# A change to a kernel

A Trainium2 kernel in raw Bass. Each change is traced through the code before it is run; then its result is given, and at the end why.

## The inputs

From the reference program:

~~~python
kernel_name = 'mk_adaln_d1_jaxref_r8_2f5bc7'
~~~

The reference program's inputs, by name, type and shape:

~~~text
L0_attn_x: float32 [16, 256, 128]
L0_attn_W_DQ: float32 [128, 32]
L0_attn_W_UQ: float32 [32, 128]
L0_attn_W_QR: float32 [32, 64]
L0_attn_W_DKV: float32 [128, 32]
L0_attn_W_UK: float32 [32, 128]
L0_attn_W_UV: float32 [32, 128]
L0_attn_W_KR: float32 [128, 4]
L0_attn_W_O: float32 [128, 128]
L0_ffn_norm_weight: float32 [128]
L0_ffn_router_weight: float32 [8, 128]
L0_ffn_gate_up_weight: float32 [8, 704, 128]
L0_ffn_down_weight: float32 [8, 128, 352]
L0_ffn_residual_alpha: float32 []
L0_c: float32 [16, 128]
L0_wmod: float32 [128, 768]
~~~

## The kernel

This version passes the check below. Parts that the changes do not touch are left out, as marked.

~~~python
import math
import numpy as np
import concourse.bass as bass
from concourse import mybir
from contextlib import ExitStack
B, S, D = 16, 256, 128
P = 128
T = S // P
H, DH, DR, DL = 16, 8, 4, 32
DQK = DH + DR
E, HID = 8, 352
HW = 3 * P
NT = B * T
NTOK = B * S
# ... lines 15 to 17 left out
E_LO = float(np.exp(np.float32(-80.0) * np.float32(SC)))
HG = 8
QR = HG * DQK
# ... lines 21 to 26 stand in the diff
QBLK = NTOK // P + 1
QROWS = QBLK * P
DUMMY = E * QBLK
NBLK = (2 * NTOK) // P + E - 1
PAYW = D + 2
PADID = 1 << 20
C_ID, C_UT, C_ONE, C_MASK, C_TRIG, C_SIGN = 0, 128, 256, 384, 512, 1024
C_IOTA = C_SIGN + NG * QR
C_BASE0 = C_IOTA + E
# ... lines 36 to 38 left out
CW = C_PAD + PAYW
W_A, W_B, W_QA, W_QB, W_K, W_V, W_O, W_R = 0, 128, 256, 448, 640, 832, 960, 1088
W_NW, W_AL, W_CT, WW = 1096, 1097, 1098, 1114
def adaln_kernel(nc, x, consts, wsmall, wmod, gup, down, out):
# ... lines 43 to 51 left out
    with ctx:
        def sb(name, shape, dt=fp32):
            return ctx.enter_context(nc.sbuf_tensor(name, shape, dt))
        def sem(name):
            return ctx.enter_context(nc.semaphore(name))
        cst = sb("cst", [P, CW])
        ws = sb("ws", [P, WW])
        wm = sb("wm", [P, 6 * D])
        xall = sb("xall", [P, NT * D])
# ... lines 61 to 69 left out
        mhalf = sb("mhalf", [P, NT])
        epst = sb("epst", [P, 2 * T])
        scT = sb("scT", [P, B])
        saT = sb("saT", [P, B])
        ca1T = sb("ca1T", [P, B])
        mrow = sb("mrow", [B, 5 * D])
        msgn = sb("msgn", [B, D])
        mabs = sb("mabs", [B, D])
        alpha = sb("alpha", [P, 1])
# ... lines 79 to 85 stand in the diff
        rk = sb("rk", [QR, NG * S])
        stq = sb("stq", [P, 2, H, S], bf16)
        stk = sb("stk", [P, 2, H, S], bf16)
        va = sb("va", [P, 2, T, H * VW])
# ... lines 90 to 92 left out
        at = sb("at", [P, T, H * DH])
# ... lines 94 to 96 left out
        mv2 = sb("mv2", [P, T, 2])
        ve2 = sb("ve2", [P, T])
        rstd2 = sb("rstd2", [P, T])
        t1 = sb("t1", [P, T, D])
        h2 = sb("h2", [P, T, D])
        gbh = sb("gbh", [P, T, D])
        h2Ts = sb("h2Ts", [P, S])
        sqj = sb("sqj", [P, D])
        ss = sb("ss", [P, T])
        ve3 = sb("ve3", [P, T])
        rstd3 = sb("rstd3", [P, T])
        pl = sb("pl", [P, 2, T, 2, PAYW])
        lg = sb("lg", [P, T, E])
        mx = sb("mx", [P, T, 8])
        mi = sb("mi", [P, T, 8], u32)
        mif = sb("mif", [P, T, 2])
        oh = sb("oh", [P, 2, T, 2, E])
        tot = sb("tot", [P, T * E], bf16)
        dif = sb("dif", [P, T])
        ex = sb("ex", [P, 2, T])
# ... lines 117 to 124 left out
        OB, FA, FB, BK = (ctx.enter_context(nc.psum_tensor(n, [P, 512], fp32)) for n in ("OB", "FA", "FB", "BK"))
        ident = cst[:, C_ID:C_ID + P]
        names = """cst_in x_in ws_in wm_in w_in bc_in0 bc_in1 modrow_out dummy_out
# ... lines 128 to 133 left out
            ss_ready ve3_ready rstd3_ready pl_ready gbh_ready base_ready lg_done lg_ready mx_ready mi_ready
            mif_ready oh_ready tot_ready dif_ready ex_ready rank_done pos_ready bank_free pd_ready destf_ready
            den_ready q_out k_out dest_ready c0_ready id_ready scat0 scat1""".split()
        s = {n: sem(n) for n in names}
        stq_in, stk_in = [s["stq0"], s["stq1"]], [s["stk0"], s["stk1"]]
        bc_in, scat = [s["bc_in0"], s["bc_in1"]], [s["scat0"], s["scat1"]]
        DMA = 16
        def need(eng, sm, value):
            if isinstance(value, int) and value <= 0:
                return
            eng.wait_ge(sm, value)
# ... lines 145 to 162 stand in the diff
            return b[1] % 2
        def half(b):
            return b[0] + b[1] // 2
        def xtile(b, t=0, n=T):
            if isinstance(b[0], int):
                return slice((num(b) * T + t) * D, (num(b) * T + t + n) * D)
            return bass.ds(b[0] * (2 * T * D) + (b[1] * T + t) * D, n * D)
        def col(b, n=1):
            if isinstance(b[0], int):
                return slice(num(b) * n, num(b) * n + n)
# ... lines 173 to 176 left out
        def _(sp):
            xv = x.rearrange("b (t p) d -> p (b t) d", p=P)
            xs = xall[:, :].rearrange("p (n d) -> p n d", d=D)
            sp.dma_start(ws[:, :], wsmall).then_inc(s["ws_in"], DMA)
# ... lines 181 to 183 left out
            sp.dma_start(cst[:, :], consts).then_inc(s["cst_in"], DMA)
# ... lines 185 to 189 left out
            sp.dma_start(queue[DUMMY * P:(DUMMY + 1) * P, :], cst[:, C_PAD:C_PAD + PAYW]).then_inc(s["dummy_out"], DMA)
            sp.wait_ge(s["modrow_out"], DMA)
            sp.wait_ge(s["z_stack"], 4)
            def load_bc(a):
                need(sp, s["base_ready"], num(a) - 1)
                src = modrow[col(a), 0:4 * D].to_broadcast([P, 4 * D])
                sp.dma_start(bc[:, par(a), :], src).then_inc(bc_in[par(a)], DMA)
            def part_out(parts, dram, arrived, ready, written, f):
                apart(sp)
                for r in ready:
                    need(sp, s[r], num(f) + 1)
                need(sp, s["pv_done"], 4 * num(f) - 7)
                sp.dma_start(dram[par(f)].rearrange("s q n -> q s n"), parts[:, :, :]).then_inc(s[written], DMA)
            def stack(dram, dst, arrived, written, side, f):
                need(sp, s[written], DMA * num(f) + DMA)
                need(sp, s["sc_done"], NPAIR * num(f) - NPAIR)
                for n, combo in enumerate(COMBOS):
# ... lines 207 to 219 stand in the diff
        @block.tensor
        def _(pe):
            mm = nc.tensor.matmul
            pe.wait_ge(s["sil_ready"], 1)
            pe.wait_ge(s["wm_in"], DMA)
            mm(FA[:, 0:B], wm[:, 0:D], scT[:, :], start=True, stop=True)
            mm(FA[:, B:2 * B], wm[:, D:2 * D], scT[:, :], start=True, stop=True)
            mm(FB[0:B, 0:4 * D], scT[:, :], wm[:, 2 * D:6 * D], start=True, stop=True).then_inc(s["mod_done"], 1)
# ... lines 228 to 234 left out
            def scores(a, p):
                if p == 0:
                    need(pe, stq_in[par(a)], (half(a) + 1) * (DMA * NC))
                    need(pe, stk_in[par(a)], (half(a) + 1) * (DMA * NC))
                need(pe, s["exp_done"], NPAIR * num(a) + (p - 1))
                for hh in range(2):
                    h = 2 * p + hh
                    dst = SCB[p % 2][:, hh, :]
                    mm(dst[:, 0:S], stk[0:KST, par(a), h, 0:P], stq[0:KST, par(a), h, 0:S], start=True, stop=True)
                    last = mm(dst[:, S:S + P], stk[0:KST, par(a), h, P:S], stq[0:KST, par(a), h, P:S],
                              start=True, stop=True)
                last.then_inc(s["sc_done"], 1)
            def values(a, g):
                need(pe, s["clip_done"], NPAIR * num(a) + (2 * g + 2))
                if g == 0:
                    need(pe, s["v_ready"], num(a) + 1)
                if g % 2 == 0:
                    need(pe, s["o_ready"], 2 * num(a) + g // 2)
                for kt in range(T):
                    for n in range(4):
                        h = 4 * g + n
                        src = pt[:, (h // 2) % 4, h % 2, 0:S] if kt == 0 else pt[:, (h // 2) % 4, h % 2, S:S + P]
# ... lines 257 to 269 stand in the diff
                    mm(R[:, 2 * E:3 * E], one_bf[:, :], tot[:, 0:E], start=True, stop=False)
                    mm(R[:, 2 * E:3 * E], one_bf[:, :], tot[:, E:2 * E], start=False, stop=True)\
                        .then_inc(s["rank_done"], 1)
                if attn:
                    scores(a, 1)
                if front:
                    need(pe, s["xn_ready"], num(f) + 1)
                    need(pe, s["k1_ready"], num(f))
                    need(pe, s["rk_ready"], num(f))
# ... lines 279 to 284 stand in the diff
                    scores(a, 2)
                if front:
                    need(pe, s["hT_ready"], num(f) + 1)
# ... lines 288 to 296 stand in the diff
                        for g in range(4):
                            last = nc.tensor.transpose((BK, FB)[t][:, g * P:(g + 1) * P],
# ... lines 299 to 306 stand in the diff
                        last = nc.tensor.transpose(BK[:, t * P:(t + 1) * P], at[:, t, :], ident)
# ... lines 308 to 326 stand in the diff
                    need(pe, s["wog_ready"], num(r) + 1)
                    for t in range(T):
                        last = mm(BK[:, S + t * D:S + (t + 1) * D], aTs[:, t * P:(t + 1) * P], wog[:, :],
                                  start=True, stop=True)
                    last.then_inc(s["wo_done"], 1)
                if attn:
# ... lines 333 to 360 stand in the diff
            af = nc.scalar.activation
            act.wait_ge(s["ws_in"], DMA)
            af(scT[:, :], ws[:, W_CT:W_CT + B], ACT.Silu).then_inc(s["sil_ready"], 1)
            act.wait_ge(s["modt_ready"], 1)
            def exps(a, p):
                need(act, s["sc_done"], NPAIR * num(a) + (p + 1))
                need(act, s["pv_done"], 4 * num(a) + (p // 2 - 1))
                af(pt[:, p % 4, :, 0:S + P], SCB[p % 2][:, :, 0:S + P], ACT.Exp, scale=SC)\
                    .then_inc(s["exp_done"], 1)
            def copy_out(a, hf):
                need(act, s["pv_done"], 4 * num(a) + (2 * hf + 2))
# ... lines 372 to 439 stand in the diff
            V = nc.vector
            tt, ts, stt, cp = V.tensor_tensor, V.tensor_scalar, V.scalar_tensor_tensor, V.tensor_copy
            dve.wait_ge(s["mod_done"], 1)
            cp(saT[:, :], FA[:, 0:B])
            ts(ca1T[:, :], FA[:, B:2 * B], 1.0, None, ALU.add).then_inc(s["modt_ready"], 1)
            dve.wait_ge(s["ws_in"], DMA)
            ts(alpha[:, :], ws[:, W_AL:W_AL + 1], -0.5, 2.0, ALU.max, ALU.min).then_inc(s["mod_step"], 1)
            ts(mrow[:, D:2 * D], FB[0:B, 2 * D:3 * D], 1.0, None, ALU.add)
            cp(mrow[:, 2 * D:3 * D], FB[0:B, D:2 * D])
            step = 1
            for src, dst in ((0, 0), (3, 3)):
# ... lines 451 to 453 left out
                ts(mabs[:, :], g_in, -2.0, None, ALU.mult).then_inc(s["mod_step"], 1)
# ... lines 455 to 458 left out
                stt(out=mrow[:, dst * D:(dst + 1) * D], in0=mabs[:, :], scalar=0.5, in1=msgn[:, :],
                    op0=ALU.max, op1=ALU.mult).then_inc(s["mod_step"], 1)
                step += 3
            dve.wait_ge(s["mod_step"], step)
            ts(mrow[:, 4 * D:5 * D], mrow[:, 3 * D:4 * D], alpha[0:B, :], None, ALU.mult).then_inc(s["mrow_ready"], 1)
            dve.wait_ge(s["cst_in"], DMA)
            cp(ut_bf[:, :], cst[:, C_UT:C_UT + P]).then_inc(s["bf_ready"], 1)
            cp(one_bf[:, :], cst[:, C_ONE:C_ONE + P]).then_inc(s["bf_ready"], 1)
            for n in range(4):
                cp(mask4[:, n, :], cst[:, C_MASK:C_MASK + P]).then_inc(s["mask_ready"], 1)
# ... lines 469 to 472 left out
            cp(idf[:, :], cst[:, C_ID0:C_ID0 + 2 * T]).then_inc(s["base_init"], 1)
            dve.wait_ge(s["x_in"], 4 * DMA)
            with dve.Fori(0, NT // 8) as m:
                for n in range(8):
                    V.bn_stats(st6[:, bass.ds(m * 8 + n, 1), :].rearrange("p a b -> p (a b)"),
                               xall[:, bass.ds(m * (8 * D) + n * D, D)]).then_inc(s["st6_ready"], 1)
# ... lines 479 to 481 left out
            tt(tmp1[:, 1, :], st6[:, :, 2], st6[:, :, 5], ALU.add).then_inc(s["stat_step"], 1)
            dve.wait_ge(s["stat_step"], 1)
            ts(mean1[:, :], mean1[:, :], 0.5, None, ALU.mult)
            tt(tmp1[:, 0, :], tmp1[:, 0, :], tmp1[:, 0, :], ALU.mult)
            ts(tmp1[:, 1, :], tmp1[:, 1, :], 1.0 / D, LN_EPS, ALU.mult, ALU.add).then_inc(s["stat_step"], 1)
            dve.wait_ge(s["stat_step"], 2)
            stt(out=tmp1[:, 1, :], in0=tmp1[:, 0, :], scalar=0.25, in1=tmp1[:, 1, :], op0=ALU.mult, op1=ALU.add)\
                .then_inc(s["mv1_ready"], 1)
            dve.wait_ge(s["rstd1_ready"], 1)
            def clip(a, p):
                need(dve, s["exp_done"], NPAIR * num(a) + (p + 1))
                diag = pt[:, p % 4, :, :].rearrange("p h (n c) -> p (h n) c", c=2 * P)[:, :, 0:P]
# ... lines 494 to 514 stand in the diff
                    need(dve, s["ex_ready"], num(q) + 1)
                    need(dve, s["dest_ready"], num(q))
                    ts(den[:, :], ex[:, par(q), :], 1.0, None, ALU.add).then_inc(s["den_ready"], 1)
                    need(dve, s["pos_ready"], num(q) + 1)
                    tt(base[:, :], rank[:, 2 * E:3 * E], base[:, :], ALU.add).then_inc(s["bank_free"], 1)
                    ohq = oh[:, par(q), :, :, :]
                    for t in range(T):
                        last = tt(pd[:, t, :, :], ohq[:, t, :, :],
                                  pos[:, t:t + 1, :].to_broadcast([P, 2, E]), ALU.mult)
# ... lines 524 to 526 left out
                    V.reciprocal(pl[:, par(q), :, 0, D], den[:, :]).then_inc(s["c0_ready"], 1)
                if attn:
                    clip(a, 1)
                if route:
                    need(dve, s["pd_ready"], num(q) + 1)
                    V.tensor_reduce(destf[:, :], pd[:, :, :, :].rearrange("p t k e -> p (t k) e"), AX.X, ALU.add)\
                        .then_inc(s["destf_ready"], 1)
                    need(dve, s["c0_ready"], num(q) + 1)
                    tt(pl[:, par(q), :, 1, D], ex[:, par(q), :], pl[:, par(q), :, 0, D], ALU.mult)
                    cp(pl[:, par(q), :, :, D + 1].bitcast(i32), idf[:, :].rearrange("p (t k) -> p t k", k=2))\
                        .then_inc(s["id_ready"], 1)
                    need(dve, s["destf_ready"], num(q) + 1)
                    cp(dest[:, par(q), :], destf[:, :]).then_inc(s["dest_ready"], 1)
                    need(dve, s["id_ready"], num(q) + 1)
# ... lines 541 to 586 stand in the diff
                    need(dve, s["ve2_ready"], num(r))
# ... lines 588 to 641 stand in the diff
            G = nc.gpsimd
            for st in (stq, stk):
                for par_ in range(2):
                    G.memset(st[64:KST, par_, :, :], 0.0).then_inc(s["z_stack"], 1)
            pool.wait_ge(s["z_stack"], 4)
            G.memset(epst[:, 0:T], LN_EPS)
            G.memset(epst[:, T:2 * T], RMS_EPS)
            G.memset(mhalf[:, :], -0.5).then_inc(s["z_half"], 1)
            G.memset(va[:, :, :, :], 1.0).then_inc(s["z_va"], 1)
# ... lines 651 to 658 stand in the diff
                    G.tensor_tensor(wog[:, :], ws[:, W_O:W_O + D], bc[:, par(r), 0:D], ALU.mult)\
                        .then_inc(s["wog_ready"], 1)
                if route:
                    apart(pool)
                    need(pool, s["dest_ready"], num(q) + 1)
                    need(pool, s["pl_ready"], num(q) + 1)
                    for t in range(T):
                        for k in range(2):
                            G.indirect_dma_start(
# ... lines 668 to 696 stand in the diff
        NE1 = E - 1
        XBUF = 8
# ... lines 699 to 752 left out
        def _(sp):
            sp.wait_ge(s["pad_ready"], 1)
            for e in range(E):
                row = sp.value_load(padi[0:1, e:e + 1], min_val=0, max_val=DUMMY * P - P)
                sp.dma_start(queue[bass.ds(row, P), :], cst[:, C_PAD:C_PAD + PAYW]).then_inc(s["padded"], DMA)
            sp.wait_ge(scat[0], B // 2 * 4 * DMA)
            sp.wait_ge(scat[1], B // 2 * 4 * DMA)
# ... lines 760 to 762 left out
            def load(b):
# ... lines 764 to 766 left out
                sp.dma_start(xb[:, slot(b), :], queue[bass.ds(row, P), :]).then_inc(xb_in[slot(b)], DMA)
# ... lines 768 to 770 left out
            sp.dma_start(gba[:, :, :], gb_rows.to_broadcast([P, B, D])).then_inc(s["gba_in"], DMA)
# ... lines 772 to 791 left out
        def _(pe):
            mm = nc.tensor.matmul
# ... lines 794 to 808 left out
            def step(k, x, g, h, d):
# ... lines 810 to 818 left out
                if x:
# ... lines 820 to 822 left out
                    nc.tensor.transpose(XP[:, 0:P], xb[:, slot(b), 0:D], ident).then_inc(s["xt_done"], 1)
# ... lines 824 to 843 left out
        def _(act):
            af = nc.scalar.activation
            act.wait_ge(s["w_in"], 2 * DMA)
            af(gu[:, :], gu[:, :], ACT.Copy, scale=ws[:, W_NW:W_NW + 1]).then_inc(s["gu_ready"], 1)
            def step(k, x, g, h, d):
                if g:
# ... lines 850 to 852 left out
                    af(sg[:, b[1] % 2, :], GUB[b[1] % 2][:, 0, 0:HID], ACT.Silu).then_inc(s["sg_ready"], 1)
                if h:
                    need(act, s["ht_done"], nb_(k) + 1)
                    need(act, s["y_done"], nb_(k) - 1)
                    af(hTs[:, k[1] % 2, :], HB[k[1] % 2][:, 0:HW], ACT.Copy).then_inc(s["hts_ready"], 1)
            block_steps(act, step)
        @block.vector
        def _(dve):
            V = nc.vector
            tt, ts, stt, cp = V.tensor_tensor, V.tensor_scalar, V.scalar_tensor_tensor, V.tensor_copy
# ... lines 863 to 867 left out
            dve.wait_ge(s["bank_free"], B)
            cp(padi[:, :], base[0:1, :]).then_inc(s["pad_ready"], 1)
# ... lines 870 to 888 left out
            ts(bi[:, 1, :], bf_[:, 1, :], float(P), None, ALU.mult).then_inc(s["table_ready"], 1)
            V.memset(hid[:, :, HID:HW], 0.0).then_inc(s["z_hid"], 1)
            def step(k, x, g, h, d):
                if x:
# ... lines 893 to 895 left out
                    cp(xTs[:, b[1] % 2, :], XP[:, 0:P]).then_inc(s["xts_ready"], 1)
# ... lines 897 to 911 left out
            for n in range(NCH):
                dve.wait_ge(s[f"yin{n}"], 2 * DMA)
                c0, c1 = n * TCH * D, (n + 1) * TCH * D
                tt(ybuf[0][:, c0:c1], ybuf[0][:, c0:c1], ybuf[1][:, c0:c1], ALU.add).then_inc(s["sum1"], 1)
# ... lines 916 to 921 left out
        def _(pool):
            G = nc.gpsimd
# ... lines 924 to 935 left out
            for n in range(NCH):
                pool.wait_ge(s["sum2"], n + 1)
                c0, c1 = n * TCH * D, (n + 1) * TCH * D
                G.tensor_tensor(xall[:, c0:c1], xall[:, c0:c1], ybuf[0][:, c0:c1], ALU.add).then_inc(s["sum3"], 1)
# ... lines 940 to 1020 left out
~~~

## The check

Each version is built for the chip and then run in the instruction-level simulator with its race detector on. The run must end, and the outputs must be finite and agree with the reference within bounds. A version can fail by a data race, a semaphore race, a deadlock, NaN or inf, wrong values, a read of memory that it has not written, or a refusal by the build. The simulator fills memory that was never written with NaN and refuses most reads of bytes that still belong to an earlier tile.

## Change 1, to the kernel above

~~~diff
--- before.py
+++ after.py
@@ -21,6 +21,7 @@
 NG = H // HG
 COMBOS = [(0, 0), (0, 1), (1, 0), (0, 2), (2, 0), (1, 1)]
 NC = len(COMBOS)
+STAGES = (-2, -1, 0, 1, 2, 3)
 KST = 96
 NPAIR = H // 2
 VW = 32
@@ -79,7 +80,7 @@
         bc = sb("bc", [P, 2, 4 * D])
         xn = sb("xn", [P, T * D])
         hT = sb("hT", [P, S])
-        cc = sb("cc", [P, 2 * S])
+        cc = sb("cc", [P, 2, 2 * S])
         qs = sb("qs", [QR, 3, NG * S], bf16)
         ks = sb("ks", [QR, 3, NG * S], bf16)
         rq = sb("rq", [QR, NG * S])
@@ -145,18 +146,17 @@
         def apart(eng):
             eng.wait_ge(s["cst_in"], DMA)
         def schedule(eng, emit):
-            emit(0, -1, True, False, False, False)
-            emit(0, 0, True, True, False, False)
-            emit(0, 1, True, True, True, False)
-            emit(0, 2, True, True, True, True)
-            emit(0, 3, True, True, True, True)
+            def stages(i):
+                return [0 <= i - behind < B for behind in STAGES]
+            for i in range(-2, 4):
+                emit((0, i), *stages(i))
             with eng.Fori(2, 7) as j:
-                emit(j, 0, True, True, True, True)
-                emit(j, 1, True, True, True, True)
-            emit(0, 14, True, True, True, True)
-            emit(0, 15, False, True, True, True)
-            emit(0, 16, False, False, True, True)
-            emit(0, 17, False, False, False, True)
+                emit((j, 0), *stages(4))
+                emit((j, 1), *stages(5))
+            for i in range(14, B + 3):
+                emit((0, i), *stages(i))
+        def batches(i):
+            return [(i[0], i[1] - behind) for behind in STAGES]
         def num(b):
             return 2 * b[0] + b[1]
         def par(b):
@@ -207,13 +207,14 @@
                     sp.dma_start(dst[n * DQK:(n + 1) * DQK, par(f), :, :],
                                  dram[par(f), combo[side]].rearrange("(r h) (g n) -> r (h g) n", h=HG, g=NG))\
                       .then_inc(arrived[par(f)], DMA)
-            def emit(j, c, front, attn, back, route):
-                f, a = (j, c + 1), (j, c)
-                if attn:
-                    load_bc(a)
+            def emit(i, front, vproj, attn, back, norm, route):
+                f, v, a, r, u, q = batches(i)
                 if front:
                     part_out(qs, qdram, stq_in, ("q1_ready", "q2_ready", "q3_ready"), "q_out", f)
                     part_out(ks, kdram, stk_in, ("k1_ready", "k2_ready", "k3_ready"), "k_out", f)
+                if attn:
+                    load_bc(a)
+                if front:
                     stack(qdram, stq, stq_in, "q_out", 0, f)
                     stack(kdram, stk, stk_in, "k_out", 1, f)
             schedule(sp, emit)
@@ -257,13 +258,17 @@
                         last = mm(OB[VW * n:VW * n + VW, (g % 2) * S + kt * P:(g % 2) * S + S],
                                   va[:, par(a), kt, h * VW:(h + 1) * VW], src, start=(kt == 0), stop=(kt == 1))
                 last.then_inc(s["pv_done"], 1)
-            def emit(j, c, front, attn, back, route):
-                f, a, r, q = (j, c + 1), (j, c), (j, c - 1), (j, c - 2)
+            def emit(i, front, vproj, attn, back, norm, route):
+                f, v, a, r, u, q = batches(i)
                 if attn:
                     scores(a, 0)
                 if route:
                     need(pe, s["tot_ready"], num(q) + 1)
-                    R = BK[:, 256:256 + 3 * E]
+                    if attn:
+                        need(pe, s["v_ready"], num(a) + 1)
+                    elif norm:
+                        need(pe, s["x2_ready"], num(u) + 1)
+                    R = FB[:, 0:3 * E]
                     mm(R[:, 0:E], ut_bf[:, :], tot[:, 0:E], start=True, stop=True)
                     mm(R[:, E:2 * E], ut_bf[:, :], tot[:, E:2 * E], start=True, stop=False)
                     mm(R[:, E:2 * E], one_bf[:, :], tot[:, 0:E], start=False, stop=True)
@@ -279,6 +284,11 @@
                     for t in range(T):
                         last = nc.tensor.transpose(FA[:, t * P:(t + 1) * P], xn[:, t * D:(t + 1) * D], ident)
                     last.then_inc(s["xT_done"], 1)
+                if norm:
+                    need(pe, s["h2_ready"], num(u) + 1)
+                    for t in range(T):
+                        last = nc.tensor.transpose(BK[:, t * P:(t + 1) * P], h2[:, t, :], ident)
+                    last.then_inc(s["h2t_done"], 1)
                 if back:
                     values(r, 3)
                 if attn:
@@ -288,9 +298,19 @@
                     mm(FA[:, 0:S], ws[:, W_A:W_A + P], hT[:, :], start=True, stop=True)
                     mm(FA[:, S:2 * S], ws[:, W_B:W_B + P], hT[:, :], start=True, stop=True)\
                         .then_inc(s["ab_done"], 1)
+                if norm:
+                    need(pe, s["h2ts_ready"], num(u) + 1)
+                    for t in range(T):
+                        last = mm(BK[:, S + t * E:S + (t + 1) * E], h2Ts[:, t * P:(t + 1) * P],
+                                  ws[:, W_R:W_R + E], start=True, stop=True)
+                    last.then_inc(s["lg_done"], 1)
+                if attn:
+                    scores(a, 3)
                 if back:
                     need(pe, s["o_ready"], 2 * num(r) + 2)
-                    need(pe, s["bank_free"], num(r))
+                    if norm:
+                        need(pe, s["lg_ready"], num(u) + 1)
+                    need(pe, s["bank_free"], num(u))
                     if attn:
                         need(pe, s["v_ready"], num(a) + 1)
                     for t in range(T):
@@ -299,8 +319,8 @@
                                                        ot[:, g, t * P:(t + 1) * P], ident)
                     last.then_inc(s["ot_done"], 1)
                 if attn:
-                    scores(a, 3)
                     values(a, 0)
+                    scores(a, 4)
                 if back:
                     need(pe, s["norm_done"], num(r) + 1)
                     for t in range(T):
@@ -308,19 +328,9 @@
                     last.then_inc(s["at_done"], 1)
                 if front:
                     need(pe, s["c_ready"], num(f) + 1)
-                    need(pe, s["v_ready"], num(f))
-                    for g in range(NG):
-                        mm(FB[0:QR, g * S:(g + 1) * S], ws[:, W_QA + g * QR:W_QA + (g + 1) * QR], cc[:, 0:S],
-                           start=True, stop=False)
-                        last = mm(FB[0:QR, g * S:(g + 1) * S], ws[:, W_QB + g * QR:W_QB + (g + 1) * QR],
-                                  cc[:, S:2 * S], start=False, stop=True)
-                    last.then_inc(s["q_done"], 1)
-                if attn:
-                    scores(a, 4)
-                if front:
                     for g in range(NG):
                         last = mm(FA[0:QR, g * S:(g + 1) * S], ws[:, W_K + g * QR:W_K + (g + 1) * QR],
-                                  cc[:, S:2 * S], start=True, stop=True)
+                                  cc[:, par(f), S:2 * S], start=True, stop=True)
                     last.then_inc(s["k_done"], 1)
                 if back:
                     need(pe, s["ats_ready"], num(r) + 1)
@@ -333,28 +343,26 @@
                     scores(a, 5)
                     values(a, 1)
                 if front:
-                    need(pe, s["q1_ready"], num(f) + 1)
-                    need(pe, s["rq_ready"], num(f) + 1)
-                    for t in range(T):
-                        last = mm(FB[:, t * P:(t + 1) * P], cc[:, S + t * P:S + (t + 1) * P],
+                    need(pe, s["v_ready"], num(v))
+                    for g in range(NG):
+                        mm(FB[0:QR, g * S:(g + 1) * S], ws[:, W_QA + g * QR:W_QA + (g + 1) * QR],
+                           cc[:, par(f), 0:S], start=True, stop=False)
+                        last = mm(FB[0:QR, g * S:(g + 1) * S], ws[:, W_QB + g * QR:W_QB + (g + 1) * QR],
+                                  cc[:, par(f), S:2 * S], start=False, stop=True)
+                    last.then_inc(s["q_done"], 1)
+                if attn:
+                    scores(a, 6)
+                if attn:
+                    scores(a, 7)
+                    values(a, 2)
+                if vproj:
+                    if front:
+                        need(pe, s["q1_ready"], num(f) + 1)
+                        need(pe, s["rq_ready"], num(f) + 1)
+                    for t in range(T):
+                        last = mm(FB[:, t * P:(t + 1) * P], cc[:, par(v), S + t * P:S + (t + 1) * P],
                                   ws[:, W_V:W_V + P], start=True, stop=True)
                     last.then_inc(s["v_done"], 1)
-                if attn:
-                    scores(a, 6)
-                if back:
-                    need(pe, s["h2_ready"], num(r) + 1)
-                    for t in range(T):
-                        last = nc.tensor.transpose(BK[:, t * P:(t + 1) * P], h2[:, t, :], ident)
-                    last.then_inc(s["h2t_done"], 1)
-                if attn:
-                    scores(a, 7)
-                    values(a, 2)
-                if back:
-                    need(pe, s["h2ts_ready"], num(r) + 1)
-                    for t in range(T):
-                        last = mm(BK[:, S + t * E:S + (t + 1) * E], h2Ts[:, t * P:(t + 1) * P],
-                                  ws[:, W_R:W_R + E], start=True, stop=True)
-                    last.then_inc(s["lg_done"], 1)
             schedule(pe, emit)
         @block.scalar
         def _(act):
@@ -372,68 +380,74 @@
                 need(act, s["ot_done"], num(a))
                 af(ot[:, 2 * hf:2 * hf + 2, :].rearrange("p g n -> p (g n)"), OB[:, :], ACT.Copy)\
                     .then_inc(s["o_ready"], 1)
-            def emit(j, c, front, attn, back, route):
-                f, a, r, q = (j, c + 1), (j, c), (j, c - 1), (j, c - 2)
+            def emit(i, front, vproj, attn, back, norm, route):
+                f, v, a, r, u, q = batches(i)
                 if attn:
                     exps(a, 0)
+                if norm:
+                    need(act, s["h2_ready"], num(u) + 1)
+                    need(act, s["ve3_ready"], num(u))
+                    for t in range(T):
+                        need(act, s["ss_ready"], 2 * num(u) + t)
+                        af(sqj[:, :], h2[:, t, :], ACT.Square, scale=D ** -0.5, accum_out=ss[:, t:t + 1])\
+                            .then_inc(s["ss_ready"], 1)
+                if attn:
                     exps(a, 1)
                 if front:
                     need(act, s["xT_done"], num(f) + 1)
                     need(act, s["ab_done"], num(f))
                     af(hT[:, :], FA[:, 0:S], ACT.Identity, scale=ca1T[:, col(f)], bias=saT[:, col(f)])\
                         .then_inc(s["hT_ready"], 1)
+                if norm:
+                    need(act, s["h2t_done"], num(u) + 1)
+                    need(act, s["lg_done"], num(u))
+                    af(h2Ts[:, :], BK[:, 0:S], ACT.Copy).then_inc(s["h2ts_ready"], 1)
                 if back:
                     copy_out(r, 1)
                 if attn:
                     exps(a, 2)
+                if norm:
+                    need(act, s["rstd3_ready"], num(u) + 1)
+                    need(act, scat[par(u)], half(u) * (DMA * 4))
+                    for t in range(T):
+                        last = af(pl[:, par(u), t, :, 0:D], h2[:, t:t + 1, :].to_broadcast([P, 2, D]), ACT.Copy,
+                                  scale=rstd3[:, t:t + 1])
+                    last.then_inc(s["pl_ready"], 1)
+                if attn:
                     exps(a, 3)
+                    exps(a, 4)
                 if back:
                     need(act, s["at_done"], num(r) + 1)
                     need(act, s["wo_done"], num(r))
                     af(aTs[:, :], BK[:, 0:S], ACT.Copy).then_inc(s["ats_ready"], 1)
                 if front:
+                    need(act, s["k_done"], num(f) + 1)
+                    need(act, s["k_out"], DMA * num(f))
+                    af(ks[:, 0, :], FA[0:QR, :], ACT.Copy).then_inc(s["k1_ready"], 1)
+                if attn:
+                    exps(a, 5)
+                if norm:
+                    need(act, s["dif_ready"], num(u) + 1)
+                    af(ex[:, par(u), :], dif[:, :], ACT.Exp).then_inc(s["ex_ready"], 1)
+                if front:
+                    need(act, s["rk_ready"], num(f) + 1)
+                    af(ks[:, 1, :], rk[:, :], ACT.Copy).then_inc(s["k2_ready"], 1)
                     need(act, s["q_done"], num(f) + 1)
                     need(act, s["q_out"], DMA * num(f))
                     af(qs[:, 0, :], FB[0:QR, :], ACT.Copy).then_inc(s["q1_ready"], 1)
                 if attn:
-                    exps(a, 4)
-                if front:
-                    need(act, s["k_done"], num(f) + 1)
-                    need(act, s["k_out"], DMA * num(f))
-                    af(ks[:, 0, :], FA[0:QR, :], ACT.Copy).then_inc(s["k1_ready"], 1)
-                if attn:
-                    exps(a, 5)
+                    exps(a, 6)
+                    copy_out(a, 0)
                 if front:
                     need(act, s["rq_ready"], num(f) + 1)
                     af(qs[:, 1, :], rq[:, :], ACT.Copy).then_inc(s["q2_ready"], 1)
-                    need(act, s["rk_ready"], num(f) + 1)
-                    af(ks[:, 1, :], rk[:, :], ACT.Copy).then_inc(s["k2_ready"], 1)
-                    need(act, s["v_done"], num(f) + 1)
-                    need(act, s["pv_done"], 4 * num(f) - 4)
-                    af(va[:, par(f), :, :].rearrange("p t (h v) -> p (t h) v", v=VW)[:, :, 0:DH],
+                if attn:
+                    exps(a, 7)
+                if vproj:
+                    need(act, s["v_done"], num(v) + 1)
+                    need(act, s["pv_done"], 4 * num(v) - 4)
+                    af(va[:, par(v), :, :].rearrange("p t (h v) -> p (t h) v", v=VW)[:, :, 0:DH],
                        FB[:, 0:S].rearrange("p (n v) -> p n v", v=DH), ACT.Copy).then_inc(s["v_ready"], 1)
-                if attn:
-                    exps(a, 6)
-                    copy_out(a, 0)
-                if back:
-                    need(act, s["h2t_done"], num(r) + 1)
-                    need(act, s["lg_done"], num(r))
-                    af(h2Ts[:, :], BK[:, 0:S], ACT.Copy).then_inc(s["h2ts_ready"], 1)
-                    need(act, s["ve3_ready"], num(r))
-                    for t in range(T):
-                        need(act, s["ss_ready"], 2 * num(r) + t)
-                        af(sqj[:, :], h2[:, t, :], ACT.Square, scale=D ** -0.5, accum_out=ss[:, t:t + 1]).then_inc(s["ss_ready"], 1)
-                if attn:
-                    exps(a, 7)
-                if back:
-                    need(act, s["rstd3_ready"], num(r) + 1)
-                    need(act, scat[par(r)], half(r) * (DMA * 4))
-                    for t in range(T):
-                        last = af(pl[:, par(r), t, :, 0:D], h2[:, t:t + 1, :].to_broadcast([P, 2, D]), ACT.Copy,
-                                  scale=rstd3[:, t:t + 1])
-                    last.then_inc(s["pl_ready"], 1)
-                    need(act, s["dif_ready"], num(r) + 1)
-                    af(ex[:, par(r), :], dif[:, :], ACT.Exp).then_inc(s["ex_ready"], 1)
             schedule(act, emit)
         @block.vector
         def _(dve):
@@ -494,21 +508,37 @@
                 stt(out=diag, in0=diag, scalar=E_LO, in1=mask4[:, :, :], op0=ALU.max, op1=ALU.min)
                 off = pt[:, p % 4, :, P:2 * P]
                 ts(off, off, E_LO, E_HI, ALU.max, ALU.min).then_inc(s["clip_done"], 1)
-            def emit(j, c, front, attn, back, route):
-                f, a, r, q = (j, c + 1), (j, c), (j, c - 1), (j, c - 2)
+            def emit(i, front, vproj, attn, back, norm, route):
+                f, v, a, r, u, q = batches(i)
+                if norm:
+                    need(dve, s["mv2_ready"], num(u) + 1)
+                    need(dve, bc_in[par(u)], (half(u) + 1) * DMA)
+                    need(dve, s["pl_ready"], num(u))
+                    need(dve, s["gbh_ready"], num(u))
+                    for t in range(T):
+                        last = stt(out=t1[:, t, :], in0=xall[:, xtile(u, t, 1)], scalar=mv2[:, t, 0:1],
+                                   in1=bc[:, par(u), D:2 * D], op0=ALU.subtract, op1=ALU.mult)
+                    last.then_inc(s["t1_ready"], 1)
+                if norm:
+                    need(dve, s["t1_ready"], num(u) + 1)
+                    need(dve, s["rstd2_ready"], num(u) + 1)
+                    for t in range(T):
+                        last = stt(out=h2[:, t, :], in0=t1[:, t, :], scalar=rstd2[:, t:t + 1],
+                                   in1=bc[:, par(u), 2 * D:3 * D], op0=ALU.mult, op1=ALU.add)
+                    last.then_inc(s["h2_ready"], 1)
+                if attn:
+                    clip(a, 0)
                 if front:
                     need(dve, s["xT_done"], num(f))
                     for t in range(T):
-                        cols = slice(num(f) * T + t, num(f) * T + t + 1) if isinstance(j, int) else \
-                            bass.ds(j * (2 * T) + (c + 1) * T + t, 1)
+                        cols = slice(num(f) * T + t, num(f) * T + t + 1) if isinstance(f[0], int) else \
+                            bass.ds(f[0] * (2 * T) + f[1] * T + t, 1)
                         last = ts(xn[:, t * D:(t + 1) * D], xall[:, xtile(f, t, 1)], mean1[:, cols], rstd1[:, cols],
                                   ALU.subtract, ALU.mult)
                     last.then_inc(s["xn_ready"], 1)
-                if attn:
-                    clip(a, 0)
                 if route:
                     need(dve, s["rank_done"], num(q) + 1)
-                    rank = BK[:, 256:256 + 3 * E]
+                    rank = FB[:, 0:3 * E]
                     tt(pos[:, :, :], rank[:, 0:T * E].rearrange("p (t e) -> p t e", e=E),
                        base[:, :].rearrange("p (o e) -> p o e", o=1).to_broadcast([P, T, E]), ALU.add)\
                         .then_inc(s["pos_ready"], 1)
@@ -541,46 +571,87 @@
                     ts(idf[:, :], idf[:, :], float(S), None, ALU.add).then_inc(s["base_init"], 1)
                 if attn:
                     clip(a, 2)
+                if norm:
+                    need(dve, s["lg_done"], num(u) + 1)
+                    need(dve, s["rstd3_ready"], num(u) + 1)
+                    for t in range(T):
+                        last = ts(lg[:, t, :], BK[:, S + t * E:S + (t + 1) * E], rstd3[:, t:t + 1], None, ALU.mult)
+                    last.then_inc(s["lg_ready"], 1)
                 if front:
                     need(dve, s["ab_done"], num(f) + 1)
-                    need(dve, s["v_done"], num(f))
-                    tt(cc[:, :], FA[:, :], cst[:, C_TRIG:C_TRIG + 2 * S], ALU.mult).then_inc(s["c_ready"], 1)
+                    need(dve, s["v_done"], num(f) - 1)
+                    tt(cc[:, par(f), :], FA[:, :], cst[:, C_TRIG:C_TRIG + 2 * S], ALU.mult)\
+                        .then_inc(s["c_ready"], 1)
+                if norm:
+                    apart(dve)
+                    need(dve, s["lg_ready"], num(u) + 1)
+                    for t in range(T):
+                        last = V.max(mx[:, t, :], lg[:, t, :])
+                    last.then_inc(s["mx_ready"], 1)
+                if attn:
+                    clip(a, 3)
                 if back:
                     need(dve, s["ot_done"], num(r) + 1)
                     need(dve, s["at_done"], num(r))
                     for t in range(T):
                         last = V.reciprocal(rden[:, t, :], (BK, FB)[t][:, :].rearrange("p (h v) -> p h v", v=VW)[:, :, DH])
                     last.then_inc(s["rden_ready"], 1)
+                if norm:
+                    apart(dve)
+                    need(dve, s["mx_ready"], num(u) + 1)
+                    for t in range(T):
+                        last = V.max_index(mi[:, t, :], mx[:, t, :], lg[:, t, :])
+                    last.then_inc(s["mi_ready"], 1)
+                    need(dve, s["ex_ready"], num(u))
+                    tt(dif[:, :], mx[:, :, 1], mx[:, :, 0], ALU.subtract).then_inc(s["dif_ready"], 1)
+                if back:
                     need(dve, s["rden_ready"], num(r) + 1)
                     for t in range(T):
                         last = tt(at[:, t, :].rearrange("p (h v) -> p h v", v=DH),
                                   (BK, FB)[t][:, :].rearrange("p (h v) -> p h v", v=VW)[:, :, 0:DH],
                                   rden[:, t, :].rearrange("p (h o) -> p h o", o=1).to_broadcast([P, H, DH]), ALU.mult)
                     last.then_inc(s["norm_done"], 1)
-                if attn:
-                    clip(a, 3)
+                if norm:
+                    need(dve, s["mi_ready"], num(u) + 1)
+                    cp(mif[:, :, :], mi[:, :, 0:2]).then_inc(s["mif_ready"], 1)
+                if attn:
+                    clip(a, 4)
+                if norm:
+                    need(dve, s["mif_ready"], num(u) + 1)
+                    ohr = oh[:, par(u), :, :, :]
+                    for t in range(T):
+                        last = tt(ohr[:, t, :, :],
+                                  cst[:, C_IOTA:C_IOTA + E].rearrange("p (o e) -> p o e", o=1).to_broadcast([P, 2, E]),
+                                  mif[:, t, :].rearrange("p (k o) -> p k o", o=1).to_broadcast([P, 2, E]), ALU.is_equal)
+                    last.then_inc(s["oh_ready"], 1)
+                if front:
+                    need(dve, s["k1_ready"], num(f) + 1)
+                    need(dve, s["k2_ready"], num(f))
+                    need(dve, s["k3_ready"], num(f))
+                    tt(rk[:, :], FA[0:QR, :], ks[:, 0, :], ALU.subtract).then_inc(s["rk_ready"], 1)
+                if attn:
+                    clip(a, 5)
+                if norm:
+                    need(dve, s["oh_ready"], num(u) + 1)
+                    need(dve, s["rank_done"], num(u))
+                    tt(tot[:, :].rearrange("p (t e) -> p t e", e=E), ohr[:, :, 0, :], ohr[:, :, 1, :], ALU.add)\
+                        .then_inc(s["tot_ready"], 1)
+                if back:
+                    need(dve, s["wo_done"], num(r) + 1)
+                    tt(xall[:, xtile(r)], BK[:, S:S + T * D], xall[:, xtile(r)], ALU.add).then_inc(s["x2_ready"], 1)
                 if front:
                     need(dve, s["q1_ready"], num(f) + 1)
                     need(dve, s["q2_ready"], num(f))
                     need(dve, s["q3_ready"], num(f))
                     tt(rq[:, :], FB[0:QR, :], qs[:, 0, :], ALU.subtract).then_inc(s["rq_ready"], 1)
-                if attn:
-                    clip(a, 4)
-                if front:
-                    need(dve, s["k1_ready"], num(f) + 1)
-                    need(dve, s["k2_ready"], num(f))
-                    need(dve, s["k3_ready"], num(f))
-                    tt(rk[:, :], FA[0:QR, :], ks[:, 0, :], ALU.subtract).then_inc(s["rk_ready"], 1)
-                if back:
-                    need(dve, s["wo_done"], num(r) + 1)
-                    tt(xall[:, xtile(r)], BK[:, S:S + T * D], xall[:, xtile(r)], ALU.add).then_inc(s["x2_ready"], 1)
+                if back:
                     apart(dve)
                     need(dve, s["x2_ready"], num(r) + 1)
                     for t in range(T):
                         last = V.bn_stats(st2[:, t, :], xall[:, xtile(r, t, 1)])
                     last.then_inc(s["st2_ready"], 1)
                 if attn:
-                    clip(a, 5)
+                    clip(a, 6)
                 if back:
                     apart(dve)
                     need(dve, s["st2_ready"], num(r) + 1)
@@ -588,54 +659,8 @@
                     for t in range(T):
                         last = V.bn_aggr(mv2[:, t, :], st2[:, t, :])
                     last.then_inc(s["mv2_ready"], 1)
-                    need(dve, s["mv2_ready"], num(r) + 1)
-                    need(dve, bc_in[par(r)], (half(r) + 1) * DMA)
-                    need(dve, s["pl_ready"], num(r))
-                    need(dve, s["gbh_ready"], num(r))
-                    for t in range(T):
-                        last = stt(out=t1[:, t, :], in0=xall[:, xtile(r, t, 1)], scalar=mv2[:, t, 0:1],
-                                   in1=bc[:, par(r), D:2 * D], op0=ALU.subtract, op1=ALU.mult)
-                    last.then_inc(s["t1_ready"], 1)
-                    need(dve, s["t1_ready"], num(r) + 1)
-                    need(dve, s["rstd2_ready"], num(r) + 1)
-                    for t in range(T):
-                        last = stt(out=h2[:, t, :], in0=t1[:, t, :], scalar=rstd2[:, t:t + 1],
-                                   in1=bc[:, par(r), 2 * D:3 * D], op0=ALU.mult, op1=ALU.add)
-                    last.then_inc(s["h2_ready"], 1)
-                if attn:
-                    clip(a, 6)
+                if attn:
                     clip(a, 7)
-                if back:
-                    need(dve, s["lg_done"], num(r) + 1)
-                    need(dve, s["rstd3_ready"], num(r) + 1)
-                    for t in range(T):
-                        last = ts(lg[:, t, :], BK[:, S + t * E:S + (t + 1) * E], rstd3[:, t:t + 1], None, ALU.mult)
-                    last.then_inc(s["lg_ready"], 1)
-                    apart(dve)
-                    need(dve, s["lg_ready"], num(r) + 1)
-                    for t in range(T):
-                        last = V.max(mx[:, t, :], lg[:, t, :])
-                    last.then_inc(s["mx_ready"], 1)
-                    apart(dve)
-                    need(dve, s["mx_ready"], num(r) + 1)
-                    for t in range(T):
-                        last = V.max_index(mi[:, t, :], mx[:, t, :], lg[:, t, :])
-                    last.then_inc(s["mi_ready"], 1)
-                    need(dve, s["ex_ready"], num(r))
-                    tt(dif[:, :], mx[:, :, 1], mx[:, :, 0], ALU.subtract).then_inc(s["dif_ready"], 1)
-                    need(dve, s["mi_ready"], num(r) + 1)
-                    cp(mif[:, :, :], mi[:, :, 0:2]).then_inc(s["mif_ready"], 1)
-                    need(dve, s["mif_ready"], num(r) + 1)
-                    ohr = oh[:, par(r), :, :, :]
-                    for t in range(T):
-                        last = tt(ohr[:, t, :, :],
-                                  cst[:, C_IOTA:C_IOTA + E].rearrange("p (o e) -> p o e", o=1).to_broadcast([P, 2, E]),
-                                  mif[:, t, :].rearrange("p (k o) -> p k o", o=1).to_broadcast([P, 2, E]), ALU.is_equal)
-                    last.then_inc(s["oh_ready"], 1)
-                    need(dve, s["oh_ready"], num(r) + 1)
-                    need(dve, s["rank_done"], num(r))
-                    tt(tot[:, :].rearrange("p (t e) -> p t e", e=E), ohr[:, :, 0, :], ohr[:, :, 1, :], ALU.add)\
-                        .then_inc(s["tot_ready"], 1)
             schedule(dve, emit)
         @block.gpsimd
         def _(pool):
@@ -651,8 +676,22 @@
             pool.wait_ge(s["z_half"], 1)
             pool.wait_ge(s["mv1_ready"], 1)
             G.tensor_tensor(rstd1[:, :], tmp1[:, 1, :], mhalf[:, :], ALU.pow).then_inc(s["rstd1_ready"], 1)
-            def emit(j, c, front, attn, back, route):
-                f, a, r, q = (j, c + 1), (j, c), (j, c - 1), (j, c - 2)
+            def emit(i, front, vproj, attn, back, norm, route):
+                f, v, a, r, u, q = batches(i)
+                if norm:
+                    need(pool, s["ss_ready"], 2 * num(u) + 2)
+                    G.tensor_tensor(ve3[:, :], ss[:, :], epst[:, T:2 * T], ALU.add)\
+                        .then_inc(s["ve3_ready"], 1)
+                    need(pool, s["ve3_ready"], num(u) + 1)
+                    need(pool, s["lg_ready"], num(u))
+                    need(pool, s["pl_ready"], num(u))
+                    G.tensor_tensor(rstd3[:, :], ve3[:, :], mhalf[:, 0:T], ALU.pow).then_inc(s["rstd3_ready"], 1)
+                    for t in range(T):
+                        last = G.tensor_tensor(gbh[:, t, :], h2[:, t, :], bc[:, par(u), 3 * D:4 * D], ALU.mult)
+                    last.then_inc(s["gbh_ready"], 1)
+                    need(pool, s["gbh_ready"], num(u) + 1)
+                    G.tensor_tensor(xall[:, xtile(u)], xall[:, xtile(u)], gbh[:, :, :].rearrange("p t d -> p (t d)"),
+                                    ALU.add).then_inc(s["base_ready"], 1)
                 if back:
                     need(pool, bc_in[par(r)], (half(r) + 1) * DMA)
                     need(pool, s["wo_done"], num(r))
@@ -668,29 +707,16 @@
                                 queue, bass.IndirectOffsetOnAxis(dest[:, par(q), 2 * t + k:2 * t + k + 1], 0),
                                 pl[:, par(q), t, k, :], None).then_inc(scat[par(q)], DMA)
                 if front:
+                    need(pool, s["k2_ready"], num(f) + 1)
+                    G.tensor_tensor(ks[:, 2, :], rk[:, :], ks[:, 1, :], ALU.subtract).then_inc(s["k3_ready"], 1)
                     need(pool, s["q2_ready"], num(f) + 1)
                     G.tensor_tensor(qs[:, 2, :], rq[:, :], qs[:, 1, :], ALU.subtract).then_inc(s["q3_ready"], 1)
-                    need(pool, s["k2_ready"], num(f) + 1)
-                    G.tensor_tensor(ks[:, 2, :], rk[:, :], ks[:, 1, :], ALU.subtract).then_inc(s["k3_ready"], 1)
                 if back:
                     need(pool, s["mv2_ready"], num(r) + 1)
                     G.tensor_tensor(ve2[:, :], mv2[:, :, 1], epst[:, 0:T], ALU.add).then_inc(s["ve2_ready"], 1)
                     need(pool, s["ve2_ready"], num(r) + 1)
                     need(pool, s["h2_ready"], num(r))
                     G.tensor_tensor(rstd2[:, :], ve2[:, :], mhalf[:, 0:T], ALU.pow).then_inc(s["rstd2_ready"], 1)
-                    need(pool, s["ss_ready"], 2 * num(r) + 2)
-                    G.tensor_tensor(ve3[:, :], ss[:, :], epst[:, T:2 * T], ALU.add)\
-                        .then_inc(s["ve3_ready"], 1)
-                    need(pool, s["ve3_ready"], num(r) + 1)
-                    need(pool, s["lg_ready"], num(r))
-                    need(pool, s["pl_ready"], num(r))
-                    G.tensor_tensor(rstd3[:, :], ve3[:, :], mhalf[:, 0:T], ALU.pow).then_inc(s["rstd3_ready"], 1)
-                    for t in range(T):
-                        last = G.tensor_tensor(gbh[:, t, :], h2[:, t, :], bc[:, par(r), 3 * D:4 * D], ALU.mult)
-                    last.then_inc(s["gbh_ready"], 1)
-                    need(pool, s["gbh_ready"], num(r) + 1)
-                    G.tensor_tensor(xall[:, xtile(r)], xall[:, xtile(r)], gbh[:, :, :].rearrange("p t d -> p (t d)"),
-                                    ALU.add).then_inc(s["base_ready"], 1)
             schedule(pool, emit)
         first.close()
         block = ctx.enter_context(nc.Block())
~~~

### Trace

1. The diff, hunk by hunk.
 - Constants: `STAGES`. `cc` becomes `[P, 2, 2*S]`, one plane per parity.
 - `schedule` emits i = -2..3, then `Fori(2, 7)` with i = 4..13, then 14..18. `batches` gives f=i+2, v=i+1, a=i, r=i-1, u=i-2, q=i-3.
 - SP: `load_bc` moves after `part_out`.
 - PE: rank moves from `BK` to `FB`. h2 transposes and logits go to stage u, early. `k` comes before `q`, and the v projection is one batch later.
 - ACT: the same regrouping; `h2Ts`, `Square`, `pl`, `ex` belong to u.
 - DVE: `t1`/`h2` open the iteration, routing logic for u is spread between clips, and `cc` is parity indexed with `v_done` at `num(f) - 1`.
 - Pool: the norm block moves first and `k3` precedes `q3`.

2. Stage indices. front is true for i=-2..13 (f=0..15), vproj -1..14, attn 0..15, back 1..16, norm 2..17, route 3..18. The loop uses `stages(4)` and `stages(5)`, all true; i=13 still has f=15, so every loop trip agrees. For j=6, c=1, f=(6,3): xall offset 6*512+3*256=3840, the last tile of 4096. For j=2, u=(2,-2): 1024-512=512, batch 2. `par` and `half` use Python floor: half((2,-2))=1, correct for batch 2. All 16 batches pass each stage once.

3. SBUF growth is 2 KiB per partition for `cc`. The large printed tensors (xall 16 KiB, stq and stk 16 KiB each, va 8 KiB) are far below the roughly 208 KiB the Trainium skill's SBUF page gives as usable. `cc[:, par(f), :]` is `[P, 512]`, matching `FA` and the trig table.

4. `cc` reuse. Does `need(dve, s["v_done"], num(f) - 1)` release the plane of f-2? At i=0, f=2 overwrites plane 0; v_done >= 1 is the v projection of batch 0, issued at i=-1 after its k and q at i=-2. At i=4, f=6 needs 5, batches 0..4. The TensorE page says matmuls complete in program order, so k and q are covered as well. Closed by that wait.

5. `FB`, users in PE order: rank(q), ot transpose t=1 (r), q(f), v(v).
 - Rank after v: `need(pe, s["v_ready"], num(a) + 1)` waits for the ACT copy of batch a, projected at the end of iteration i-1. At i=16 and 17 attn is false, and `x2_ready` of u follows `norm_done` of u, the last FB reader from the prior back stage. Rank of q=13 was also released at i=16 by `bank_free`.
 - At i=18 neither branch runs. Previous user: rank(14) at i=17, read by DVE. `tot_ready` >= 16 comes from `tot` of u=15 at i=17, issued after DVE passed its waits on `c0_ready` and `destf_ready` of that route block; VectorE is strict FIFO, so the rank reads precede it.
 - ot after rank: `need(pe, s["bank_free"], num(u))`: u=q+1, so rank(q) was consumed. At i=3 that is bank_free >= 1. The `pos` read precedes it through `pos_ready`.
 - q after ot: PE already waited `norm_done` of r for the `at` transposes.
 - v after q: `q1_ready` and `rq_ready` of f. At i=14, front is false and q is absent, so the condition is right.

6. Start of `FB`: at i=-2 q(0) is written but no v follows, and at i=-1 q(1) waits `v_ready` >= 0, which `need` skips. Can q(1) overwrite before ACT and DVE read q(0)? PE at i=-1 waits `hT_ready` >= 2 first. ACT issues that hT after `q1` of batch 0 and after `need(act, s["rq_ready"], num(f) + 1)` with value 1 for `q2`. Both FB readers are thus finished. Closed by ACT order with that wait.

7. `BK`: h2 transposes(u), logits(u), ot t=0 (r), at, wo. The h2 transposes need `h2_ready(u)`, which descends from `mv2`, `st2` and `x2_ready(u)`, the last BK reader. Logits wait `h2ts_ready`, so ACT is off the bank. ot waits `lg_ready(u)`, so DVE is off it. at waits `norm_done`, wo waits `ats_ready`. No two engines meet there.

8. `FA`: xT waits `k1_ready` and `rk_ready` of f-1; ab waits hT; k waits `c_ready`, after DVE took `cc`. The rank chains and q accumulations finish one column group before the next `start=True`, so clearing bits in the bank harms nothing.

9. h2, pl, bc reuse. `h2(u)` waits `pl_ready` >= u and `gbh_ready` >= u; ACT passed `h2t_done` of u-1 before that pl, so the PE transpose is covered. `rstd3` waits lg and pl of u-1. `mv2(r)` is written after this iteration's `t1(u)` read, and `ve2_ready` >= r covers Pool. `rstd2(r)` waits `h2_ready` >= r, i.e. u included. `load_bc(a)` shares parity with u: `base_ready` >= a-1 = u+1, which follows t1, h2 and gbh; wog(u) fed x2(u) earlier. `tot(u)` waits `rank_done` >= u, meaning rank(q) consumed it.

10. Scatter data. DVE writes `dest[par(q)]` and pl's extra columns; is the q-2 scatter done? DVE passed `pl_ready` >= u = q+1, and ACT's pl(q) waited `scat[par]` for half(q)*64. At i=18 norm is absent, but `ex_ready` >= 16 follows pl(15) on ACT. Closed.

11. DRAM and stacks. `part_out` f=i+2 waits `pv_done` >= 4f-7 = 4a+1, values(a,0) of the present iteration. Those values follow scores whose `stq_in`/`stk_in` waits prove stack(f-2) has read qdram and kdram. `stack` waits sc_done >= 8(f-1) = 8(a+1). At i=0 these are 1 and 8.

12. Could these waits deadlock? SP stalls until the current scores finish, but PE never waits in iteration i for stack(i+2) or bc(i). ACT `q1` needs only the previous `q_out`. Steady walk:
 - DVE h2 needs prior mv2; ACT Square, Pool rstd3; PE sc0, rank, sc1, xT, h2t, values(r,3) with clip(r,7) done; sc2 needs exps0.
 - ab needs hT, logits need h2Ts, both before exps2 on ACT; sc3 needs exps1. DVE clip2, lg; then ot gets `o_ready` 2r+2 from copy_out(r,1).
 - values(a,0) needs clip1 and the same `o_ready`; sc4 needs exps2; DVE clip3 needs exps3, then rden after ot; norm precedes clip4; at, ACT aTs, k, wo.
 - sc5; values(a,1) needs clips 0..3; k1 precedes rk, rk precedes k2, then q1 after PE q. ACT exps5 is before k2 and needs only sc5 and values(a,0).
 - x2 after wo, rq after q1, sc6, exps6, copy_out(a,0) with pv 4a+2; sc7 needs exps5; values(a,2) needs clips 0..5 and `o_ready` 2a+1; v needs rq. No cycle.
 - Pool's wog needs the prior `load_bc`, and route needs `dest_ready`, both available before its k3 wait.

13. va: v copy waits pv_done >= 4v-4 = 4i, values(r,3), issued early in iteration i. The `z_va` wait lies in lines left out, unchanged; PE start-up lines 228 to 234 are unseen.

14. Weighing: no fault found. The riskiest new access is the rank write in `FB`, closed by `need(pe, s["v_ready"], num(a) + 1)`, its `x2_ready` branch and, at i=18, `tot_ready`; next is q(1) at i=-1, closed by `hT_ready`. A pass is forecast.

Verdict before the run: it passes the check (chance of passing: 86 in 100).

### Result

The version passed the check.

## Why change 1 passed

A near version failed with a data race:

~~~text
PsumBankConflict: PSUM bank conflict (core 0): PE WRITE(BK) and the earlier DVE READ(BK) both use PSUM bank 7, partitions 0-31, and nothing orders them: the earlier instruction is DVE instruction #178 and engine PE is only synchronized with DVE instructions through #177.
Prior Instruction I-2490 : DVE TensorTensor wait:S[rank_done]>=1 out=[dt.float32@pos_set:[[16, 128], [1, 16]]] in=[dt.float32@BK_set+256:[[512, 128], [1, 16]], dt.float32@base_set:[[8, 128], [0, 2], [1, 8]]] op=AluOpType.add  update:S[pos_ready]++1
[cut]
~~~

From that version to this one:

~~~diff
--- before.py
+++ after.py
@@ -265,7 +265,9 @@
                 if route:
                     need(pe, s["tot_ready"], num(q) + 1)
-                    if norm:
+                    if attn:
+                        need(pe, s["v_ready"], num(a) + 1)
+                    elif norm:
                         need(pe, s["x2_ready"], num(u) + 1)
-                    R = BK[:, 256:256 + 3 * E]
+                    R = FB[:, 0:3 * E]
                     mm(R[:, 0:E], ut_bf[:, :], tot[:, 0:E], start=True, stop=True)
                     mm(R[:, E:2 * E], ut_bf[:, :], tot[:, E:2 * E], start=True, stop=False)
@@ -299,5 +301,4 @@
                 if norm:
                     need(pe, s["h2ts_ready"], num(u) + 1)
-                    need(pe, s["bank_free"], num(u))
                     for t in range(T):
                         last = mm(BK[:, S + t * E:S + (t + 1) * E], h2Ts[:, t * P:(t + 1) * P],
@@ -310,4 +311,5 @@
                     if norm:
                         need(pe, s["lg_ready"], num(u) + 1)
+                    need(pe, s["bank_free"], num(u))
                     if attn:
                         need(pe, s["v_ready"], num(a) + 1)
@@ -537,5 +539,5 @@
                 if route:
                     need(dve, s["rank_done"], num(q) + 1)
-                    rank = BK[:, 256:256 + 3 * E]
+                    rank = FB[:, 0:3 * E]
                     tt(pos[:, :, :], rank[:, 0:T * E].rearrange("p (t e) -> p t e", e=E),
                        base[:, :].rearrange("p (o e) -> p o e", o=1).to_broadcast([P, T, E]), ALU.add)\
~~~

The weakest place is the rank result. PE writes it early in an iteration, DVE reads it in the `pos` and `base` adds, and PE must not write that bank meanwhile.

The near version kept it in `BK[:, 256:256 + 3 * E]` and waited on `bank_free` only before the logits. The h2 transposes into `BK[:, 0:256]` come earlier. They wait on `h2_ready`, which DVE raises before the `pos` add, so nothing ordered them against it. The message names a `PE WRITE(BK)` and the DVE add with `rank_done>=1`, so q=0 at i=3. PE is synchronized through #177, likely the last `xn` instruction behind `xn_ready`; the add is #178. The writer is likely an h2 transpose, as its line is cut. Disjoint columns do not help: the PSUM page's rule is per bank and quadrant.

Here rank uses `FB`. The next `FB` write is the ot transpose, behind `need(pe, s["bank_free"], num(u))`, which is 1 at i=3. Before rank, `v_ready` frees `FB` from ACT's copy, or `x2_ready` from DVE. The kernel before the change also had rank in `BK`, but its first later `BK` write was the ot transpose behind `need(pe, s["bank_free"], num(r))`.

On a chip. No chip run of this version is shown, and a pass in the simulator leaves that open.

The trace in hindsight. The forecast was right. Step 5 decided it: it lists the users of `FB` in PE order and closes rank to ot with `bank_free` >= 1 at i=3, the wait the near version had placed too late for its `BK` rank. Step 7 covers the other half, since `BK` no longer holds rank when the h2 transposes write it. Step 13 names left-out lines for `z_va` and PE start-up; the pass settles those doubts for the simulator only. Step 5's i=18 case, which rests on VectorE order behind `tot_ready`, also raised no report there.

To carry over. When PE work is moved earlier in a software pipeline, list every PSUM bank's users in the new PE order and check that the first write after each DVE or ACT read waits for that read, even at disjoint columns.
